# A change to a kernel

A Trainium2 kernel in raw Bass. Each change is traced through the code before it is run; then its result is given, and at the end why.

## The inputs

From the reference program:

~~~python
kernel_name = 'mk_adaln_ffn_d1_seqx_r8_1e8ca2'
~~~

The reference program's inputs, by name, type and shape:

~~~text
x: float32 [32, 32, 256]
itok_B_1_198: int32 [32]
L0_cond_weights: float32 [200, 32, 32]
L0_ffn_expert_bias: float32 [8]
L0_ffn_gate_w: float32 [8, 256]
L0_ffn_w1: float32 [8, 128, 256]
L0_ffn_w2: float32 [8, 256, 128]
L0_ffn_w3: float32 [8, 128, 256]
L0_ffn_sw1: float32 [128, 256]
L0_ffn_sw2: float32 [256, 128]
L0_ffn_sw3: float32 [128, 256]
~~~

## The kernel

This version passes the check below. Lines that stand in the diff are not repeated here, as marked.

~~~python
from contextlib import ExitStack
import concourse.bass as bass
# ... lines 3 to 8 stand in the diff
ACT = mybir.ActivationFunctionType
AX_X = mybir.AxisListType.X
P = 128
BATCH, CH, DIM = 32, 32, 256
KT = DIM // P
TOKENS = BATCH * CH
TILES = TOKENS // P
PER_TILE = P // CH
GROUPS = 2
GT = TOKENS // GROUPS
GTILES = TILES // GROUPS
EXPERTS = 8
# ... lines 21 to 28 stand in the diff
            return ctx.enter_context(nc.sbuf_tensor(name, shape, dt))
        def psum(name, shape):
            return ctx.enter_context(nc.psum_tensor(name, shape, F32))
        def sem(name):
            return ctx.enter_context(nc.semaphore(name))
        x_in = sb("x_in", [P, TILES, DIM])
        index_sb = sb("index_sb", [BATCH, 1], I32)
        cond_rows = sb("cond_rows", [BATCH, CH, CH])
# ... lines 37 to 44 stand in the diff
        xt_hi = sb("xt_hi", [P, KT, TOKENS], F32R)
        xt_lo = sb("xt_lo", [P, KT, TOKENS], F32R)
        w13_hi = [sb(f"w13_hi{i}", [P, W13], F32R) for i in range(2)]
        w13_lo = [sb(f"w13_lo{i}", [P, W13], F32R) for i in range(2)]
# ... lines 49 to 60 stand in the diff
        sa = [sb(f"sa{i}", [P, GT]) for i in range(2)]
        sbb = [sb(f"sb{i}", [P, GT]) for i in range(2)]
        silu = [sb(f"silu{i}", [P, GT]) for i in range(2)]
        hidden = [sb(f"hidden{i}", [P, GT]) for i in range(2)]
# ... lines 65 to 103 stand in the diff
        hidden_ready = sem("hidden_ready")
        hid_hi_ready = sem("hid_hi_ready")
        hid_lo_ready = sem("hid_lo_ready")
        summed = sem("summed")
        w13_hi_ready = sem("w13_hi_ready")
        w13_lo_ready = sem("w13_lo_ready")
        w2_hi_ready = sem("w2_hi_ready")
        w2_lo_ready = sem("w2_lo_ready")
# ... lines 112 to 137 stand in the diff
                    sp.dma_start(out[:, m, g * GT:(g + 1) * GT],
                                 result[:, m, g * GT:(g + 1) * GT]).then_inc(out_stored, 16)
            sp.wait_ge(out_stored, 16 * GROUPS * KT)
        @block.gpsimd
        def _(pool):
            pool.wait_ge(index_loaded, 16)
# ... lines 144 to 297 stand in the diff
                dve.wait_ge(hid_hi_ready, n - 1)
# ... lines 299 to 359 stand in the diff
                        if m == 0 and i == 2:
                            pe.wait_ge(hid_lo_ready, n + 1)
# ... lines 362 to 388 stand in the diff
    import concourse.bacc as bacc
    from concourse.bass_utils import run_bass_kernel_spmd
    x = np.asarray(x)
    x_tiles = x.reshape(TILES, P, DIM).transpose(1, 0, 2)
    residual = x.reshape(TOKENS, KT, P).transpose(2, 1, 0)
    def turned(w, sw):
        return np.concatenate([np.asarray(sw)[None], np.asarray(w)]).transpose(2, 0, 1)
    def halves(w):
        return w.reshape(KT, P, EXPERTS + 1, 1, HID).transpose(1, 2, 0, 3, 4)
    w13 = np.concatenate([halves(turned(L0_ffn_w1, L0_ffn_sw1)), halves(turned(L0_ffn_w3, L0_ffn_sw3))], axis=3)
    w2 = turned(L0_ffn_w2, L0_ffn_sw2)
    weights = np.concatenate([w13.reshape(P, EXPERTS + 1, W13), w2], axis=2)
    gate = np.asarray(L0_ffn_gate_w).T.reshape(KT, P, EXPERTS).transpose(1, 0, 2)
    arrays = {
        "x": x_tiles,
        "index": np.asarray(itok_B_1_198).reshape(BATCH, 1),
        "cond_w": np.asarray(L0_cond_weights).reshape(-1, CH * CH),
        "bias": np.asarray(L0_ffn_expert_bias),
        "gate": gate,
        "weights": weights,
        "residual": residual,
    }
    arrays = {name: np.ascontiguousarray(a) for name, a in arrays.items()}
    nc = bacc.Bacc("TRN2", target_bir_lowering=False, num_devices=1)
    args = [nc.dram_tensor(name, a.shape, mybir.dt.from_np(a.dtype), kind="ExternalInput").ap()
            for name, a in arrays.items()]
    scratch = nc.dram_tensor("scratch", (EXPERTS * TILES, P), F32, kind="Internal").ap()
    out = nc.dram_tensor("out", (P, KT, TOKENS), F32, kind="ExternalOutput").ap()
    adaln_ffn_kernel(nc, *args, scratch, out)
    got = run_bass_kernel_spmd(nc, [arrays], core_ids=[0]).results[0]["out"]
    return got.transpose(2, 1, 0).reshape(BATCH, CH, DIM)
~~~

## The check

Each version is built for the chip and then run in the instruction-level simulator with its race detector on. The run must end, and the outputs must be finite and agree with the reference within bounds. A version can fail by a data race, a semaphore race, a deadlock, NaN or inf, wrong values, a read of memory that it has not written, or a refusal by the build. The simulator fills memory that was never written with NaN and refuses most reads of bytes that still belong to an earlier tile. The race detector takes semaphore waits and drains, with what follows from them, as order. Queue order serves between TensorE's matmuls and transposes, except in the row-tile case below; on another engine it does not order a compute instruction's write after an earlier compute instruction's read, whatever the distance. It also counts as data races, when nothing orders them, two engines on one PSUM bank and 32-partition quadrant, reads included; two matmuls from different row tiles of one tiling mode into one bank and quadrant; and two Pool instructions in which different Q7 cores both read or both write the same 16 partitions, the cores being counted from each operand's start partition. A wait on an engine's compute instruction covers its earlier compute instructions. Most reads of SBUF or PSUM bytes last written under another tensor's name are refused, padding included.

## Change 1, to the kernel above

~~~diff
--- before.py
+++ after.py
@@ -3,6 +3,7 @@
 from concourse import mybir
 F32 = mybir.dt.float32
 F32R = mybir.dt.float32r
+BF16 = mybir.dt.bfloat16
 I32 = mybir.dt.int32
 U32 = mybir.dt.uint32
 ALU = mybir.AluOpType
@@ -21,8 +22,9 @@
 HID = 128
 W13 = KT * 2 * HID
 WCOLS = W13 + DIM
-STEPS = GROUPS * (EXPERTS + 1)
+PAIRS = EXPERTS // 2
 HBUFS = 4
+WARM_UP = 20
 def adaln_ffn_kernel(nc, x, index, cond_w, bias, gate, weights, residual, scratch, out):
     with ExitStack() as ctx:
         def sb(name, shape, dt=F32):
@@ -37,8 +39,9 @@
         cond_turned = sb("cond_turned", [CH, CH, BATCH])
         cond_diag = sb("cond_diag", [P, TILES, P])
         gate_in = sb("gate_in", [P, KT, EXPERTS])
-        gate_hi = sb("gate_hi", [P, KT, EXPERTS], F32R)
-        gate_lo = sb("gate_lo", [P, KT, EXPERTS], F32R)
+        gate_hi = sb("gate_hi", [P, KT, P], F32R)
+        gate_lo = sb("gate_lo", [P, KT, P], F32R)
+        logit_t = sb("logit_t", [EXPERTS, TOKENS])
         bias_sb = sb("bias_sb", [P, EXPERTS])
         w_in = sb("w_in", [P, EXPERTS + 1, WCOLS])
         residual_sb = sb("residual_sb", [P, KT, TOKENS])
@@ -49,12 +52,24 @@
         w2_hi = [sb(f"w2_hi{i}", [P, DIM], F32R) for i in range(2)]
         w2_lo = [sb(f"w2_lo{i}", [P, DIM], F32R) for i in range(2)]
         identity = sb("identity", [P, P])
-        earlier = sb("earlier", [P, EXPERTS, EXPERTS])
         score = sb("score", [P, TILES, EXPERTS])
         biased = sb("biased", [P, TILES, EXPERTS])
-        above = sb("above", [P, TILES, EXPERTS, EXPERTS])
-        tied = sb("tied", [P, TILES, EXPERTS, EXPERTS])
-        rank = sb("rank", [P, TILES, EXPERTS])
+        top = sb("top", [P, TILES, 8])
+        within = sb("within", [P, TILES, EXPERTS])
+        second = sb("second", [P, TILES, EXPERTS])
+        second_count = sb("second_count", [P, TILES, EXPERTS])
+        both = sb("both", [P, TILES])
+        served = sb("served", [P, TILES, EXPERTS])
+        eights = sb("eights", [P, 1])
+        falling_i = sb("falling_i", [1, EXPERTS], I32)
+        falling = sb("falling", [1, EXPERTS])
+        count8 = sb("count8", [1, EXPERTS])
+        key = sb("key", [1, EXPERTS])
+        key_sorted = sb("key_sorted", [1, EXPERTS])
+        used = sb("used", [1, EXPERTS])
+        unkeyed = sb("unkeyed", [1, EXPERTS])
+        order = sb("order", [1, 2 * EXPERTS], I32)
+        pairs = sb("pairs", [1, 1], I32)
         chosen = sb("chosen", [P, EXPERTS, TILES])
         chosen_t = sb("chosen_t", [EXPERTS * TILES, P])
         scale = sb("scale", [P, EXPERTS, TOKENS])
@@ -65,39 +80,48 @@
         hid_hi = [sb(f"hid_hi{i}", [P, GT], F32R) for i in range(HBUFS)]
         hid_lo = [sb(f"hid_lo{i}", [P, GT], F32R) for i in range(HBUFS)]
         result = sb("result", [P, KT, TOKENS])
-        warm = sb("warm", [P, 1])
+        warm = sb("warm", [P, GT], BF16)
         a_ps = [psum(f"a_ps{i}", [P, GT]) for i in range(2)]
         b_ps = [psum(f"b_ps{i}", [P, GT]) for i in range(2)]
         out_ps = [[psum(f"out_ps{m}{g}", [P, GT]) for g in range(GROUPS)] for m in range(KT)]
+        logit_ps = (a_ps[1], b_ps[1])
         score_ps = a_ps[1][:, 0:TILES * EXPERTS]
         chosen_ps = b_ps[1][0:EXPERTS * TILES, 0:P]
+        count_ps = a_ps[1][0:1, P:P + TILES * EXPERTS]
         index_loaded = sem("index_loaded")
         x_loaded = [sem(f"x_loaded{g}") for g in range(GROUPS)]
         gate_loaded = sem("gate_loaded")
         shared_loaded = sem("shared_loaded")
         routed_loaded = sem("routed_loaded")
         residual_loaded = sem("residual_loaded")
+        gather_started = sem("gather_started")
         cond_gathered = sem("cond_gathered")
+        warm_zeroed = sem("warm_zeroed")
         diag_zeroed = sem("diag_zeroed")
         cond_turned_ready = sem("cond_turned_ready")
         diag_ready = sem("diag_ready")
-        identity_blank = sem("identity_blank")
+        constants_blank = sem("constants_blank")
         constants_ready = sem("constants_ready")
         mixed_ready = sem("mixed_ready")
         xt_hi_ready = sem("xt_hi_ready")
         xt_lo_ready = sem("xt_lo_ready")
         gate_hi_ready = sem("gate_hi_ready")
         gate_lo_ready = sem("gate_lo_ready")
-        gate_done = sem("gate_done")
+        logit_done = sem("logit_done")
+        logit_t_ready = sem("logit_t_ready")
+        logit_turned = sem("logit_turned")
         score_ready = sem("score_ready")
         routing = sem("routing")
+        served_ready = sem("served_ready")
         chosen_ready = sem("chosen_ready")
         chosen_turned = sem("chosen_turned")
+        counted = sem("counted")
+        ordering = sem("ordering")
+        order_ready = sem("order_ready")
         chosen_t_ready = sem("chosen_t_ready")
         scale_written = sem("scale_written")
         scale_loaded = sem("scale_loaded")
         ab_ready = sem("ab_ready")
-        ab_used = sem("ab_used")
         sa_ready = sem("sa_ready")
         sb_ready = sem("sb_ready")
         silu_ready = sem("silu_ready")
@@ -112,26 +136,40 @@
         result_ready = sem("result_ready")
         out_stored = sem("out_stored")
         block = ctx.enter_context(nc.Block())
+        def pairs_to_run(engine):
+            engine.wait_ge(order_ready, 2)
+            return engine.value_load(pairs[0:1, 0:1], min_val=1, max_val=PAIRS)
+        def expert_of(engine, turn):
+            at = turn - 1
+            cell = order[0:1, at:at + 1] if isinstance(at, int) else order[0:1, bass.ds(at, 1)]
+            return engine.value_load(cell, min_val=0, max_val=EXPERTS - 1)
         @block.sync
         def _(sp):
             sp.dma_start(index_sb[:], index).then_inc(index_loaded, 16)
-            for g in range(GROUPS):
-                sp.dma_start(x_in[:, g * GTILES:(g + 1) * GTILES, :],
-                             x[:, g * GTILES:(g + 1) * GTILES, :]).then_inc(x_loaded[g], 16)
+            sp.dma_start(x_in[:, 0:GTILES, :], x[:, 0:GTILES, :]).then_inc(x_loaded[0], 16)
+            sp.wait_ge(gather_started, 1)
+            sp.dma_start(x_in[:, GTILES:TILES, :], x[:, GTILES:TILES, :]).then_inc(x_loaded[1], 16)
             sp.dma_start(gate_in[:], gate).then_inc(gate_loaded, 16)
             sp.dma_start(bias_sb[:], bias.partition_broadcast(P)).then_inc(gate_loaded, 16)
             sp.dma_start(w_in[:, 0, :], weights[:, 0, :]).then_inc(shared_loaded, 16)
-            half = EXPERTS // 2
-            for e in (1, 1 + half):
-                sp.dma_start(w_in[:, e:e + half, :], weights[:, e:e + half, :]).then_inc(routed_loaded, 16)
+            for e in (1, 1 + PAIRS):
+                sp.dma_start(w_in[:, e:e + PAIRS, :], weights[:, e:e + PAIRS, :]).then_inc(routed_loaded, 16)
+            sp.dma_start(residual_sb[:], residual).then_inc(residual_loaded, 16)
             sp.wait_ge(chosen_t_ready, 1)
             sp.dma_start(scratch, chosen_t[:]).then_inc(scale_written, 16)
+            rows = scratch.rearrange("(e t) c -> e (t c)", e=EXPERTS)
+            def load_scale(turn, cell):
+                e = expert_of(sp, turn)
+                sp.dma_start(scale[:, cell, :], rows[bass.ds(e, 1), :].to_broadcast([P, TOKENS])).then_inc(scale_loaded, 16)
+            running = pairs_to_run(sp)
             sp.wait_ge(scale_written, 16)
-            row = scratch.rearrange("r c -> (r c)")
-            for e in (0, half):
-                sp.dma_start(scale[:, e:e + half, :].rearrange("p e t -> p (e t)"),
-                             row[e * TOKENS:(e + half) * TOKENS].partition_broadcast(P)).then_inc(scale_loaded, 16)
-            sp.dma_start(residual_sb[:], residual).then_inc(residual_loaded, 16)
+            for turn in (1, 2):
+                load_scale(turn, turn - 1)
+            with sp.Fori(1, PAIRS) as i:
+                with sp.If(running > i):
+                    sp.wait_ge(scale_loaded, i * 32)
+                    for k in (1, 2):
+                        load_scale(i * 2 + k, bass.ds(i * 2 + (k - 1), 1))
             for g in range(GROUPS):
                 for m in range(KT):
                     sp.wait_ge(result_ready, g * KT + m + 1)
@@ -144,154 +182,194 @@
             pool.indirect_dma_start(
                 out=cond_rows[:].rearrange("b c d -> b (c d)"), out_offset=None,
                 in_=cond_w, in_offset=bass.IndirectOffsetOnAxis(ap=index_sb[:].bitcast(U32), axis=0),
+                engine_sem=gather_started,
             ).then_inc(cond_gathered, 16)
-            pool.memset(identity[:], 0.0).then_inc(identity_blank, 1)
-            pool.memset(earlier[:], 1.0).then_inc(identity_blank, 1)
-            pool.wait_ge(identity_blank, 2)
+            pool.memset(identity[:], 0.0).then_inc(constants_blank, 1)
+            pool.memset(within[:], 1.0).then_inc(constants_blank, 1)
+            pool.memset(eights[:], 8.0).then_inc(constants_ready, 1)
+            pool.memset(order[:], 0).then_inc(constants_ready, 1)
+            pool.iota(falling_i[:], pattern=[[-1, EXPERTS]], base=EXPERTS - 1,
+                      channel_multiplier=0).then_inc(constants_ready, 1)
+            pool.wait_ge(constants_blank, 2)
             pool.affine_select(out=identity[:], in_=identity[:], compare_op=ALU.not_equal, fill=1.0,
                                base=0, pattern=[[-1, P]], channel_multiplier=1).then_inc(constants_ready, 1)
-            pool.affine_select(out=earlier[:], in_=earlier[:], compare_op=ALU.is_gt, fill=0.0,
-                               base=0, pattern=[[1, EXPERTS], [-1, EXPERTS]],
-                               channel_multiplier=0).then_inc(constants_ready, 1)
-            def w13_low(e, slot, source):
-                pool.wait_ge(w13_hi_ready, e + 1)
+            pool.memset(within[:, :, 0:1], 0.0).then_inc(constants_ready, 1)
+            def w13_low(turn, slot, source):
+                pool.wait_ge(w13_hi_ready, turn + 1)
                 pool.tensor_tensor(w13_lo[slot][:], w_in[:, source, 0:W13], w13_hi[slot][:].bitcast(F32),
                                    ALU.subtract).then_inc(w13_lo_ready, 1)
-            def w2_low(e, slot, source):
-                pool.wait_ge(w2_hi_ready, e + 1)
+            def w2_low(turn, slot, source):
+                pool.wait_ge(w2_hi_ready, turn + 1)
                 pool.tensor_tensor(w2_lo[slot][:], w_in[:, source, W13:WCOLS], w2_hi[slot][:].bitcast(F32),
                                    ALU.subtract).then_inc(w2_lo_ready, 1)
+            def pair(turn):
+                first, then, next_ = (expert_of(pool, turn + k) for k in range(3))
+                w13_low(turn + 1, 0, bass.ds(then + 1, 1))
+                w2_low(turn, 1, bass.ds(first + 1, 1))
+                w13_low(turn + 2, 1, bass.ds(next_ + 1, 1))
+                w2_low(turn + 1, 0, bass.ds(then + 1, 1))
             w13_low(0, 0, 0)
-            w13_low(1, 1, 1)
             w2_low(0, 0, 0)
-            with pool.Fori(0, EXPERTS // 2 - 1) as i:
-                for k in (1, 2):
-                    e = i * 2 + k
-                    w13_low(e + 1, (k + 1) % 2, bass.ds(e + 1, 1))
-                    w2_low(e, k % 2, bass.ds(e, 1))
-            w13_low(EXPERTS, 0, EXPERTS)
-            w2_low(EXPERTS - 1, 1, EXPERTS - 1)
-            w2_low(EXPERTS, 0, EXPERTS)
+            running = pairs_to_run(pool)
+            w13_low(1, 1, bass.ds(expert_of(pool, 1) + 1, 1))
+            pair(1)
+            with pool.Fori(1, PAIRS) as i:
+                with pool.If(running > i):
+                    pair(i * 2 + 1)
         @block.scalar
         def _(act):
-            def w13_high(e, slot, source, reuse=True):
-                if reuse:
-                    act.wait_ge(ab_ready, (e - 2) * 4 + 4)
+            def w13_high(slot, source):
                 act.copy(w13_hi[slot][:], w_in[:, source, 0:W13]).then_inc(w13_hi_ready, 1)
-            def w2_high(e, slot, source, reuse=True):
-                if reuse:
-                    act.wait_ge(summed, (e - 2) * 4 + 4)
+            def w2_high(slot, source):
                 act.copy(w2_hi[slot][:], w_in[:, source, W13:WCOLS]).then_inc(w2_hi_ready, 1)
-            def silu_step(n, k, reuse=True):
+            def silu_step(n, k):
                 act.wait_ge(sa_ready, n - 1)
                 act.wait_ge(hidden_ready, n - 1)
                 act.activation(silu[k % 2][:], sa[k % 2][:], ACT.Silu).then_inc(silu_ready, 1)
-            def high_step(n, k, reuse=True):
+            def high_step(n, k):
                 act.wait_ge(hidden_ready, n + 1)
-                if reuse:
-                    act.wait_ge(summed, (n - HBUFS) * 2 + 2)
                 act.copy(hid_hi[k % HBUFS][:], hidden[k % 2][:]).then_inc(hid_hi_ready, 1)
             act.wait_ge(gate_loaded, 32)
-            act.copy(gate_hi[:], gate_in[:]).then_inc(gate_hi_ready, 1)
+            act.wait_ge(gate_hi_ready, 1)
+            act.copy(gate_hi[:, :, 0:EXPERTS], gate_in[:]).then_inc(gate_hi_ready, 1)
             act.wait_ge(shared_loaded, 16)
-            w13_high(0, 0, 0, reuse=False)
+            w13_high(0, 0)
+            w2_high(0, 0)
             for g in range(GROUPS):
                 act.wait_ge(mixed_ready, g + 1)
                 for m in range(KT):
                     act.copy(xt_hi[:, m, g * GT:(g + 1) * GT], out_ps[m][g][:]).then_inc(xt_hi_ready, 1)
-            act.wait_ge(gate_done, 1)
+            for g in range(GROUPS):
+                act.wait_ge(logit_done, g + 1)
+                act.copy(logit_t[:, g * GT:(g + 1) * GT], logit_ps[g][0:EXPERTS, :]).then_inc(logit_t_ready, 1)
+            act.wait_ge(logit_turned, 1)
             act.activation(score[:].rearrange("p t e -> p (t e)"), score_ps, ACT.Sigmoid).then_inc(score_ready, 1)
-            for n in range(GROUPS):
-                act.wait_ge(ab_ready, 2 * n + 1)
-                act.activation(silu[n][:], a_ps[n][:], ACT.Silu).then_inc(silu_ready, 1)
-                if n == 0:
-                    act.wait_ge(routed_loaded, 32)
-                    w13_high(1, 1, 1, reuse=False)
-                else:
-                    w2_high(0, 0, 0, reuse=False)
-                high_step(n, n, reuse=False)
+            act.wait_ge(ab_ready, 1)
+            act.activation(silu[0][:], a_ps[0][:], ACT.Silu).then_inc(silu_ready, 1)
             act.wait_ge(chosen_turned, 1)
             act.copy(chosen_t[:], chosen_ps).then_inc(chosen_t_ready, 1)
-            def expert(e, k, source13, source2, last=False):
-                n = e * 2
-                silu_step(n, 2 * k)
-                if not last:
-                    w13_high(e + 1, (k + 1) % 2, source13)
-                high_step(n, 2 * k)
-                silu_step(n + 1, 2 * k + 1)
-                w2_high(e, k % 2, source2)
-                high_step(n + 1, 2 * k + 1)
-            silu_step(2, 2)
-            w13_high(2, 0, 2)
-            high_step(2, 2, reuse=False)
-            silu_step(3, 3)
-            w2_high(1, 1, 1, reuse=False)
-            high_step(3, 3, reuse=False)
-            with act.Fori(0, EXPERTS // 2 - 1) as i:
-                for k in (2, 3):
-                    e = i * 2 + k
-                    expert(e, k, bass.ds(e + 1, 1), bass.ds(e, 1))
-            expert(EXPERTS, EXPERTS, None, EXPERTS, last=True)
+            high_step(0, 0)
+            running = pairs_to_run(act)
+            act.wait_ge(routed_loaded, 32)
+            w13_high(1, bass.ds(expert_of(act, 1) + 1, 1))
+            act.wait_ge(ab_ready, 3)
+            act.activation(silu[1][:], a_ps[1][:], ACT.Silu).then_inc(silu_ready, 1)
+            high_step(1, 1)
+            def pair(turn):
+                first, then, next_ = (expert_of(act, turn + k) for k in range(3))
+                n = turn * 2
+                silu_step(n, 2)
+                w13_high(0, bass.ds(then + 1, 1))
+                high_step(n, 2)
+                silu_step(n + 1, 3)
+                w2_high(1, bass.ds(first + 1, 1))
+                high_step(n + 1, 3)
+                silu_step(n + 2, 4)
+                w13_high(1, bass.ds(next_ + 1, 1))
+                high_step(n + 2, 4)
+                silu_step(n + 3, 5)
+                w2_high(0, bass.ds(then + 1, 1))
+                high_step(n + 3, 5)
+            pair(1)
+            with act.Fori(1, PAIRS) as i:
+                with act.If(running > i):
+                    pair(i * 2 + 1)
         @block.vector
         def _(dve):
+            dve.memset(warm[:], 0.0).then_inc(warm_zeroed, 1)
             dve.memset(cond_diag[:], 0.0).then_inc(diag_zeroed, 1)
+            dve.memset(gate_hi[:].bitcast(F32), 0.0).then_inc(gate_hi_ready, 1)
+            dve.memset(gate_lo[:].bitcast(F32), 0.0).then_inc(gate_lo_ready, 1)
             dve.wait_ge(cond_gathered, 16)
             dve.transpose(cond_turned[:], cond_rows[:].rearrange("b c d -> b d c")).then_inc(cond_turned_ready, 1)
             dve.wait_ge(cond_turned_ready, 1)
             dve.wait_ge(diag_zeroed, 1)
-            for j in range(PER_TILE):
-                dve.tensor_copy(cond_diag[j * CH:(j + 1) * CH, :, j * CH:(j + 1) * CH],
-                                cond_turned[:].rearrange("c d (i j) -> c i d j", j=PER_TILE)[:, :, :, j]
-                                ).then_inc(diag_ready, 1)
-            dve.wait_ge(gate_hi_ready, 1)
-            dve.tensor_tensor(gate_lo[:], gate_in[:], gate_hi[:].bitcast(F32), ALU.subtract).then_inc(gate_lo_ready, 1)
+            turned = cond_turned[:].rearrange("c d (i j) -> c i d j", j=PER_TILE)
+            for g in range(GROUPS):
+                tiles = slice(g * GTILES, (g + 1) * GTILES)
+                for j in range(PER_TILE):
+                    dve.tensor_copy(cond_diag[j * CH:(j + 1) * CH, tiles, j * CH:(j + 1) * CH],
+                                    turned[:, tiles, :, j]).then_inc(diag_ready, 1)
+            dve.wait_ge(gate_hi_ready, 2)
+            dve.wait_ge(gate_lo_ready, 1)
+            dve.tensor_tensor(gate_lo[:, :, 0:EXPERTS], gate_in[:], gate_hi[:, :, 0:EXPERTS].bitcast(F32),
+                              ALU.subtract).then_inc(gate_lo_ready, 1)
+            dve.wait_ge(constants_ready, 5)
+            dve.tensor_copy(falling[:], falling_i[:]).then_inc(ordering, 1)
             for g in range(GROUPS):
                 for m in range(KT):
                     dve.wait_ge(xt_hi_ready, g * KT + m + 1)
                     dve.tensor_tensor(xt_lo[:, m, g * GT:(g + 1) * GT], out_ps[m][g][:],
                                       xt_hi[:, m, g * GT:(g + 1) * GT].bitcast(F32),
                                       ALU.subtract).then_inc(xt_lo_ready, 1)
+            steps = [0]
+            def then(instruction, done=None):
+                steps[0] += 1
+                instruction.then_inc(routing, 1)
+                dve.wait_ge(routing, steps[0])
+            grid = [P, TILES, EXPERTS]
+            highest, runner = top[:, :, 0:1], top[:, :, 1:2]
+            dve.wait_ge(score_ready, 1)
+            then(dve.tensor_tensor(biased[:], score[:],
+                                   bias_sb[:].rearrange("p (o e) -> p o e", o=1).to_broadcast(grid), ALU.add))
+            for t in range(TILES):
+                last = dve.max(top[:, t, :], biased[:, t, :])
+            then(last)
+            dve.tensor_tensor(second[:], biased[:], runner.to_broadcast(grid), ALU.is_equal).then_inc(routing, 1)
+            dve.tensor_tensor(both[:].rearrange("p (t o) -> p t o", o=1), highest, runner,
+                              ALU.is_equal).then_inc(routing, 1)
+            dve.tensor_tensor(served[:], biased[:], runner.to_broadcast(grid), ALU.is_gt).then_inc(routing, 1)
+            steps[0] += 3
+            dve.wait_ge(routing, steps[0])
+            then(dve.tensor_tensor_scan(second_count[:].rearrange("p t e -> p (t e)"),
+                                        within[:].rearrange("p t e -> p (t e)"),
+                                        second[:].rearrange("p t e -> p (t e)"), 0.0, ALU.mult, ALU.add))
+            then(dve.scalar_tensor_tensor(out=second_count[:], in0=second_count[:], scalar=-1.0,
+                                          in1=both[:].rearrange("p (t o) -> p t o", o=1).to_broadcast(grid),
+                                          op0=ALU.add, op1=ALU.is_le))
+            then(dve.tensor_tensor(second[:], second[:], second_count[:], ALU.mult))
+            dve.tensor_tensor(served[:], served[:], second[:], ALU.add).then_inc(served_ready, 1)
+            dve.wait_ge(served_ready, 1)
+            dve.tensor_tensor(chosen[:].rearrange("p e t -> p t e"), served[:], score[:],
+                              ALU.mult).then_inc(chosen_ready, 1)
+            def shared(n):
+                dve.wait_ge(ab_ready, 2 * n + 2)
+                dve.wait_ge(silu_ready, n + 1)
+                dve.tensor_tensor(hidden[n][:], silu[n][:], b_ps[n][:], ALU.mult).then_inc(hidden_ready, 1)
             def low_step(n, k):
                 dve.wait_ge(hid_hi_ready, n + 1)
                 dve.tensor_tensor(hid_lo[k % HBUFS][:], hidden[k % 2][:], hid_hi[k % HBUFS][:].bitcast(F32),
                                   ALU.subtract).then_inc(hid_lo_ready, 1)
-            dve.wait_ge(score_ready, 1)
-            dve.tensor_tensor(biased[:], score[:],
-                              bias_sb[:].rearrange("p (o e) -> p o e", o=1).to_broadcast([P, TILES, EXPERTS]),
-                              ALU.add).then_inc(routing, 1)
-            dve.wait_ge(routing, 1)
-            other = biased[:].rearrange("p t (o e) -> p t o e", o=1).to_broadcast([P, TILES, EXPERTS, EXPERTS])
-            own = biased[:].rearrange("p t (e o) -> p t e o", o=1).to_broadcast([P, TILES, EXPERTS, EXPERTS])
-            dve.tensor_tensor(above[:], other, own, ALU.is_gt).then_inc(routing, 1)
-            dve.tensor_tensor(tied[:], other, own, ALU.is_equal).then_inc(routing, 1)
-            dve.wait_ge(constants_ready, 2)
-            dve.wait_ge(routing, 3)
-            dve.tensor_tensor(tied[:], tied[:],
-                              earlier[:].rearrange("p (o e) f -> p o e f", o=1)
-                              .to_broadcast([P, TILES, EXPERTS, EXPERTS]), ALU.mult).then_inc(routing, 1)
-            dve.wait_ge(routing, 4)
-            dve.tensor_tensor(above[:], above[:], tied[:], ALU.add).then_inc(routing, 1)
-            dve.wait_ge(routing, 5)
-            dve.tensor_reduce(rank[:], above[:], AX_X, ALU.add).then_inc(routing, 1)
-            dve.wait_ge(routing, 6)
-            dve.scalar_tensor_tensor(out=chosen[:].rearrange("p e t -> p t e"), in0=rank[:], scalar=2.0,
-                                     in1=score[:], op0=ALU.is_lt, op1=ALU.mult).then_inc(chosen_ready, 1)
-            for n in range(GROUPS):
-                dve.wait_ge(ab_ready, 2 * n + 2)
-                dve.wait_ge(silu_ready, n + 1)
-                dve.tensor_tensor(hidden[n][:], silu[n][:], b_ps[n][:], ALU.mult).then_inc(hidden_ready, 1)
-                low_step(n, n)
-            def step(n, k, e, first=False):
-                g = k % 2
-                span = scale[:, e, g * GT:(g + 1) * GT]
-                if len(span.shape) == 3:
-                    span = span.rearrange("p o t -> p (o t)")
+            dve.wait_ge(counted, 1)
+            dve.tensor_reduce(count8[:], count_ps.rearrange("o (t e) -> o e t", e=EXPERTS), AX_X,
+                              ALU.add).then_inc(ordering, 1)
+            dve.wait_ge(ordering, 2)
+            dve.scalar_tensor_tensor(out=key[:], in0=count8[:], scalar=8.0, in1=falling[:],
+                                     op0=ALU.min, op1=ALU.add).then_inc(ordering, 1)
+            dve.wait_ge(ordering, 3)
+            dve.max(key_sorted[:], key[:]).then_inc(ordering, 1)
+            dve.wait_ge(ordering, 4)
+            dve.tensor_scalar(used[:], key_sorted[:], 7.5, None, ALU.is_gt).then_inc(ordering, 1)
+            dve.tensor_scalar(unkeyed[:], key_sorted[:], -1.0, 7.0, ALU.mult, ALU.add).then_inc(ordering, 1)
+            dve.wait_ge(ordering, 6)
+            dve.scalar_tensor_tensor(out=order[:, 0:EXPERTS], in0=used[:], scalar=8.0, in1=unkeyed[:],
+                                     op0=ALU.mult, op1=ALU.add).then_inc(order_ready, 1)
+            dve.tensor_reduce(count8[:, 0:1], used[:].rearrange("o (i k) -> o k i", k=2)[:, 0, :], AX_X,
+                              ALU.add).then_inc(ordering, 1)
+            dve.wait_ge(ordering, 7)
+            dve.tensor_copy(pairs[:], count8[:, 0:1]).then_inc(order_ready, 1)
+            shared(0)
+            low_step(0, 0)
+            shared(1)
+            low_step(1, 1)
+            running = pairs_to_run(dve)
+            def step(n, k, span, former=True):
                 dve.wait_ge(ab_ready, n * 2 + 1)
                 dve.wait_ge(silu_ready, n - 1)
                 dve.tensor_tensor(sa[k % 2][:], a_ps[k % 2][:], span, ALU.mult).then_inc(sa_ready, 1)
                 dve.wait_ge(ab_ready, n * 2 + 2)
                 dve.tensor_tensor(sbb[k % 2][:], b_ps[k % 2][:], span, ALU.mult).then_inc(sb_ready, 1)
-                if not first:
+                if former:
                     low_step(n - 1, k - 1)
                 dve.wait_ge(silu_ready, n + 1)
                 dve.wait_ge(sb_ready, n - 1)
@@ -299,61 +377,70 @@
                 dve.tensor_tensor(hidden[k % 2][:], silu[k % 2][:], sbb[k % 2][:],
                                   ALU.mult).then_inc(hidden_ready, 1)
             dve.wait_ge(scale_loaded, 32)
-            step(2, 2, 0, first=True)
-            step(3, 3, 0)
-            with dve.Fori(0, EXPERTS // 2 - 1) as i:
-                for k in range(4, 8):
-                    step(i * 4 + k, k, bass.ds(i * 2 + (k // 2 - 1), 1))
-            for n in (STEPS - 2, STEPS - 1):
-                step(n, n, EXPERTS - 1)
-            low_step(STEPS - 1, STEPS - 1)
+            for n in range(2, 6):
+                step(n, n, scale[:, n // 2 - 1, n % 2 * GT:(n % 2 + 1) * GT], former=n > 2)
+            with dve.Fori(1, PAIRS) as i:
+                with dve.If(running > i):
+                    dve.wait_ge(scale_loaded, i * 32 + 32)
+                    for k in range(2, 6):
+                        span = scale[:, bass.ds(i * 2 + (k // 2 - 1), 1), k % 2 * GT:(k % 2 + 1) * GT]
+                        step(i * 4 + k, k, span.rearrange("p o t -> p (o t)"))
+            n = running * 4
+            low_step(n + 1, 1)
             dve.wait_ge(residual_loaded, 16)
             for g in range(GROUPS):
                 for m in range(KT):
-                    dve.wait_ge(summed, 2 * (STEPS - 2 + g) + m + 1)
+                    dve.wait_ge(summed, n * 2 + (2 * g + m + 1))
                     dve.tensor_tensor(result[:, m, g * GT:(g + 1) * GT], out_ps[m][g][:],
                                       residual_sb[:, m, g * GT:(g + 1) * GT], ALU.add).then_inc(result_ready, 1)
         @block.tensor
         def _(pe):
-            pe.wait_ge(diag_ready, PER_TILE)
+            pe.wait_ge(warm_zeroed, 1)
+            for _ in range(WARM_UP):
+                pe.matmul(a_ps[0][:], warm[:, 0:P], warm[:], start=True, stop=True)
             for g in range(GROUPS):
                 pe.wait_ge(x_loaded[g], 16)
+                pe.wait_ge(diag_ready, PER_TILE * (g + 1))
                 for t in range(g * GTILES, (g + 1) * GTILES):
                     for m in range(KT):
                         col = (t - g * GTILES) * P
                         last = pe.matmul(out_ps[m][g][:, col:col + P], x_in[:, t, m * P:(m + 1) * P],
                                          cond_diag[:, t, :], start=True, stop=True)
                 last.then_inc(mixed_ready, 1)
-            pe.wait_ge(gate_lo_ready, 1)
+            pe.wait_ge(gate_hi_ready, 2)
+            pe.wait_ge(gate_lo_ready, 2)
             for g in range(GROUPS):
                 pe.wait_ge(xt_hi_ready, KT * (g + 1))
                 pe.wait_ge(xt_lo_ready, KT * (g + 1))
-                for t in range(g * GTILES, (g + 1) * GTILES):
-                    passes = [(xv, gv, m) for m in range(KT)
-                              for xv, gv in ((xt_hi, gate_hi), (xt_hi, gate_lo), (xt_lo, gate_hi))]
-                    for i, (xv, gv, m) in enumerate(passes):
-                        last = pe.matmul(score_ps[:, t * EXPERTS:(t + 1) * EXPERTS], xv[:, m, t * P:(t + 1) * P],
-                                         gv[:, m, :], start=(i == 0), stop=(i == len(passes) - 1))
-            last.then_inc(gate_done, 1)
-            def up_step(n, k, e, slot):
+                passes = [(gv, xv, m) for gv, xv in ((gate_hi, xt_hi), (gate_lo, xt_hi), (gate_hi, xt_lo))
+                          for m in range(KT)]
+                for i, (gv, xv, m) in enumerate(passes):
+                    last = pe.matmul(logit_ps[g][:], gv[:, m, :], xv[:, m, g * GT:(g + 1) * GT],
+                                     start=(i == 0), stop=(i == len(passes) - 1))
+                last.then_inc(logit_done, 1)
+            pe.wait_ge(constants_ready, 5)
+            pe.wait_ge(logit_t_ready, GROUPS)
+            for t in range(TILES):
+                last = pe.transpose(score_ps[:, t * EXPERTS:(t + 1) * EXPERTS], logit_t[:, t * P:(t + 1) * P],
+                                    identity[0:EXPERTS, 0:EXPERTS])
+            last.then_inc(logit_turned, 1)
+            def up_step(turn, k, slot):
                 g = k % 2
-                if k >= 2:
-                    pe.wait_ge(hidden_ready if k < 4 else sb_ready, n - 1 if k < 4 else n - 3)
                 if g == 0:
-                    pe.wait_ge(w13_hi_ready, e + 1)
-                    pe.wait_ge(w13_lo_ready, e + 1)
+                    pe.wait_ge(w13_hi_ready, turn + 1)
+                    pe.wait_ge(w13_lo_ready, turn + 1)
                 for which, bank in enumerate((a_ps[k % 2], b_ps[k % 2])):
                     for m in range(KT):
                         col = (m * 2 + which) * HID
-                        for i, (wv, xv) in enumerate(((w13_hi[slot], xt_hi), (w13_hi[slot], xt_lo), (w13_lo[slot], xt_hi))):
-                            last = pe.matmul(bank[:], wv[:, col:col + HID], xv[:, m, g * GT:(g + 1) * GT],
+                        for i, (wv, xv) in enumerate(((w13_hi, xt_hi), (w13_hi, xt_lo), (w13_lo, xt_hi))):
+                            last = pe.matmul(bank[:], wv[slot][:, col:col + HID], xv[:, m, g * GT:(g + 1) * GT],
                                              start=(m == 0 and i == 0), stop=(m == KT - 1 and i == 2))
                     last.then_inc(ab_ready, 1)
-            def down_step(n, k, e, slot, first=False, final=False):
+            def down_step(turn, n, k, slot, first=False, final=False):
                 g = k % 2
                 if g == 0:
-                    pe.wait_ge(w2_hi_ready, e + 1)
-                    pe.wait_ge(w2_lo_ready, e + 1)
+                    pe.wait_ge(w2_hi_ready, turn + 1)
+                    pe.wait_ge(w2_lo_ready, turn + 1)
                 pe.wait_ge(hid_hi_ready, n + 1)
                 for m in range(KT):
                     for i, (wv, hv) in enumerate(((w2_hi, hid_hi), (w2_lo, hid_hi), (w2_hi, hid_lo))):
@@ -362,27 +449,35 @@
                         last = pe.matmul(out_ps[m][g][:], wv[slot][:, m * P:(m + 1) * P], hv[k % HBUFS][:],
                                          start=first and i == 0, stop=final and i == 2, skip_group_check=True)
                     last.then_inc(summed, 1)
-            up_step(0, 0, 0, 0)
-            pe.wait_ge(score_ready, 1)
-            up_step(1, 1, 0, 0)
-            pe.wait_ge(hidden_ready, 2)
+            up_step(0, 0, 0)
+            pe.wait_ge(served_ready, 1)
+            pe.matmul(count_ps, eights[:], served[:].rearrange("p t e -> p (t e)"), start=True,
+                      stop=True).then_inc(counted, 1)
             pe.wait_ge(chosen_ready, 1)
-            pe.wait_ge(constants_ready, 2)
             pe.transpose(chosen_ps, chosen[:].rearrange("p e t -> p (e t)"), identity[:]).then_inc(chosen_turned, 1)
-            up_step(2, 2, 1, 1)
-            down_step(0, 0, 0, 0, first=True)
             pe.wait_ge(chosen_t_ready, 1)
-            up_step(3, 3, 1, 1)
-            down_step(1, 1, 0, 0, first=True)
-            with pe.Fori(0, EXPERTS // 2 - 1) as i:
-                for k in range(4, 8):
-                    up_step(i * 4 + k, k, i * 2 + k // 2, (k // 2) % 2)
-                    down_step(i * 4 + (k - 2), k - 2, i * 2 + (k // 2 - 1), (k // 2 - 1) % 2)
-            for n in (STEPS - 2, STEPS - 1):
-                up_step(n, n, EXPERTS, 0)
-                down_step(n - 2, n - 2, EXPERTS - 1, 1)
-            for n in (STEPS - 2, STEPS - 1):
-                down_step(n, n, EXPERTS, 0, final=True)
+            pe.wait_ge(ordering, 2)
+            up_step(0, 1, 0)
+            for k in (0, 1):
+                down_step(0, k, k, 0, first=True)
+            running = pairs_to_run(pe)
+            for n in (2, 3):
+                up_step(1, n, 1)
+            for n in (4, 5):
+                pe.wait_ge(sb_ready, n - 3)
+                up_step(2, n, 0)
+                down_step(1, n - 2, n - 2, 1)
+            with pe.Fori(1, PAIRS) as i:
+                with pe.If(running > i):
+                    turn = i * 2 + 1
+                    for k in range(2, 6):
+                        n = i * 4 + k
+                        pe.wait_ge(sb_ready, n - 3)
+                        up_step(turn + (k // 2 - 1), k, k // 2 % 2)
+                        down_step(turn + (k // 2 - 2), n - 2, k - 2, (k // 2 - 1) % 2)
+            n = running * 4
+            for g in range(GROUPS):
+                down_step(running * 2, n + g, g, 0, final=True)
 def kernel(x, itok_B_1_198, L0_cond_weights, L0_ffn_expert_bias, L0_ffn_gate_w, L0_ffn_w1, L0_ffn_w2, L0_ffn_w3,
            L0_ffn_sw1, L0_ffn_sw2, L0_ffn_sw3):
     import numpy as np
~~~

### Trace

1. Hunks in order.
- BF16, `PAIRS = 4` and `WARM_UP = 20` are added, and STEPS goes.
- `gate_hi/gate_lo` widen to `[P, KT, P]`. `logit_t`, routing tiles and the `order`/`pairs` integers are new; `above`, `tied`, `rank` and `earlier` go.
- PSUM aliases: `logit_ps` on `a_ps[1]`/`b_ps[1]`, `count_ps` on `a_ps[1]` columns 128..191.
- Semaphores for logits, counts, ordering and warm-up are new; `ab_used` goes.
- SP: gated second x load, residual load earlier, per-expert scale loads.
- Pool, ScalarE, VectorE, TensorE: expert order read at run time, `Fori(1, PAIRS)` with `If(running > i)`, reuse waits removed, new logit path and routing.

2. Space. Additions are about 4 KiB (`logit_t`), 2 KiB of gate growth and 1 KiB of warm; `above`, `tied` and `earlier` free 4.25 KiB. The large tiles total near 160 KiB of about 208. PSUM stays at eight banks. Closed.

3. Front end. TensorE waits `warm_zeroed` before reading `warm`. The warm-up writes `a_ps[0]`, which nobody reads before `up_step(0, 0, 0)` restarts it. VectorE increments `diag_ready` four times per half, and the group-g matmuls wait `PER_TILE * (g + 1)`: 4, then 8. Half 1 copies touch tiles 4..7 while TensorE reads 0..3, so they are disjoint. SP's wait on `gather_started` depends on Pool, which waits only for `index_loaded`, issued earlier. That `engine_sem` raises the semaphore at issue cannot be read from the printed lines.

4. Gate. VectorE's memset of `gate_hi` gives `gate_hi_ready` 1; ScalarE waits 1, copies, gives 2; VectorE waits 2 plus its own `gate_lo_ready` 1, giving `gate_lo_ready` 2. TensorE waits both at 2. Columns 8..127 are zeros, so every weight byte is written. `gate_in` reaches VectorE through ScalarE's `gate_loaded` 32.

5. Logits. Group 0 fills `a_ps[1]`, group 1 `b_ps[1]`. ScalarE copies partitions 0..7 after `logit_done` g+1, while TensorE is on the other bank. The transposes into `score_ps`, again in `a_ps[1]`, wait `logit_t_ready` 2. Each takes [8, 128] with an 8x8 identity and gives [128, 8] at column 8t: tile-major, as `score` is viewed. `constants_ready` has five Pool increments (eights, order, iota, identity, within) and the wait is 5. Closed.

6. Routing arithmetic. `within` is 0 at expert 0 of each tile and 1 elsewhere, so the scan restarts per tile. With distinct top two, `both` = 0 and the first element equal to the runner-up passes (count-1 <= 0). With a tied top, `is_gt` gives none and the first two equals pass. This is the old rank < 2 rule. `routing` goes 1, 2, 5, 6, 7, 8 with matching waits. `dve.max` signals only from the last tile, and that wait covers the earlier ones. Each max input has eight elements.

7. Expert order. Counts are multiples of 8; min 8 plus `falling` 7-e gives 15-e for used, 7-e for unused. Sorted, `unkeyed` is e-8 or e, and adding 8·used restores e. Used keys are at least 8, above 7.5. Summing `used` at positions 0, 2, 4, 6 gives ceil(used/2). `ordering` is 1 (falling), 2 (count8), 3, 4, 5 and 6, 7: every wait matches. `order[8]`, reached by turn 7+2, is Pool's zero, so it selects legal row 1 of `w_in`, and that prefetch is never multiplied. An odd used count adds an unused expert with scale 0, harmless.

8. Bank sharing at the routing point. The count matmul waits `served_ready`, after ScalarE's score read. The chosen transpose goes to `b_ps[1]`, while VectorE reads `a_ps[1]`. `up_step(0, 1, 0)` writes both only after `chosen_t_ready` 1 and `ordering` 2, so both readers are done. Deadlock? ScalarE needs `ab_ready` 1 and `chosen_turned`; neither depends on its later `high_step(0, 0)`. VectorE finishes `order_ready` before `shared(0)`. Closed.

9. First banks of routed work. `up_step(1, 2, 1)` lost its own wait. Before it, `down_step(0, 1, 1, 0)` waits `hid_hi_ready` 2, hence `hidden_ready` 2, hence every read of the four a/b banks. For n=4 the wait is `sb_ready` 1, the n=2 read; n=5 waits 2; in the loop n=6 waits 3. `sbb` follows `sa` on VectorE, so both banks are covered.

10. Does ScalarE overwrite weights in use? In pair(1), `w13_high(0, ...)` follows `silu_step(2)`: `sa_ready` 1 needs `ab_ready` 5, and matmuls complete in order, so up steps 0 and 1 are finished. `w13_high(1, ...)` follows `sa_ready` 3, hence `ab_ready` 9, past steps 2 and 3. `w2_high(0, ...)` follows `sa_ready` 4 and up step 5, issued after down step 2, so turn 0's downs are done. Pair(3): `w2_high(1)` follows up 7, after down 4, past downs 2 and 3. Pool writes the low halves only after the matching high counts, inheriting this order. Closed.

11. Hidden slots. k=2..5 maps to slots 2, 3, 0, 1 and n=4i+k agrees modulo 4. `high_step(n)` waits `hidden_ready` n+1, which needs up n, issued after down n-3, so down n-4 has read its slot. Does `hidden` overwrite what `low_step(n-2)` reads? `silu_step(n)` waits `sa_ready` n-1, an instruction after that low step, and VectorE waits its result. `sbb` reuse: `low_step(n-2)` waited on ScalarE's copy, which waited on hidden(n-2). Closed.

12. Progress and tail, running=1. Down 2 needs `hid_lo_ready` 3 from step 3; down 3 needs 4, given inside step 4 after up 4, already issued. The tail's n=4 needs w2 counts 3, given by pair(1); `low_step(5, 1)` supplies low 6. Result waits are `summed` 9..12, equal to 2n+2g+m+1. running=4: last turn 8, steps 16 and 17, sum 36. Skipped trips skip waits and increments on all engines alike.

13. Scale loads. The first pair fills cells 0 and 1; trip i waits `i * 32` before two more DMAs, so VectorE's `i * 32 + 32` cannot be met by mixed completions. Cells 2i, 2i+1 match k//2-1. `scratch` rows e·8+t flatten to row e of `rows`. In the loop the destination is [P, 1, TOKENS] against a [P, TOKENS] source: equal element counts, but the extra unit dimension in a DMA is not settled by the printed lines. The passing engine copies take such a view of `w_in`; for DMAs this stays an open builder risk, and the Trainium skill does not say.

14. Weighing. No ordering, count or value fault was found. The riskiest access is ScalarE overwriting `w13_hi`/`w2_hi` without its old waits, closed by `act.wait_ge(sa_ready, n - 1)` with TensorE completing in order. The remaining doubt is build acceptance of the loop's scale DMA and the run-time branches. The forecast is a pass.

Verdict before the run: it passes the check (chance of passing: 77 in 100).

### Result

The version passed the check.

## Why change 1 passed

A near version failed with a data race:

~~~text
PsumBankConflict: PSUM bank conflict (core 0): DVE READ(b_ps1) and the earlier PE WRITE(b_ps1) both use PSUM bank 3, partitions 0-31, and nothing orders them: the earlier instruction is PE instruction #70 and engine DVE is only synchronized with PE instructions through #69.
Prior Instruction I-1032 :  PE Matmult wait:S[chosen_ready]>=1 out=[dt.float32@b_ps1_set:[[512, 64], [1, 128]]] in=[dt.float32@identity_set:[[128, 128], [1, 128]], dt.float32@chosen_set:[[64, 128], [1, 64]]] start_tensor_calc=True stop_tensor_calc=True is_transpose=True tile_size=(128, 64) tile_position=(0, 0)  update:S[chosen_turned]++1
[cut]
~~~

From that version to this one:

~~~diff
--- before.py
+++ after.py
@@ -88,5 +88,5 @@
         score_ps = a_ps[1][:, 0:TILES * EXPERTS]
         chosen_ps = b_ps[1][0:EXPERTS * TILES, 0:P]
-        count_ps = b_ps[1][0:1, P:P + TILES * EXPERTS]
+        count_ps = a_ps[1][0:1, P:P + TILES * EXPERTS]
         index_loaded = sem("index_loaded")
         x_loaded = [sem(f"x_loaded{g}") for g in range(GROUPS)]
@@ -362,6 +362,7 @@
             low_step(0, 0)
             shared(1)
+            low_step(1, 1)
             running = pairs_to_run(dve)
-            def step(n, k, span, first=False):
+            def step(n, k, span, former=True):
                 dve.wait_ge(ab_ready, n * 2 + 1)
                 dve.wait_ge(silu_ready, n - 1)
@@ -369,5 +370,6 @@
                 dve.wait_ge(ab_ready, n * 2 + 2)
                 dve.tensor_tensor(sbb[k % 2][:], b_ps[k % 2][:], span, ALU.mult).then_inc(sb_ready, 1)
-                low_step(n - 1, k - 1)
+                if former:
+                    low_step(n - 1, k - 1)
                 dve.wait_ge(silu_ready, n + 1)
                 dve.wait_ge(sb_ready, n - 1)
@@ -377,5 +379,5 @@
             dve.wait_ge(scale_loaded, 32)
             for n in range(2, 6):
-                step(n, n, scale[:, n // 2 - 1, n % 2 * GT:(n % 2 + 1) * GT])
+                step(n, n, scale[:, n // 2 - 1, n % 2 * GT:(n % 2 + 1) * GT], former=n > 2)
             with dve.Fori(1, PAIRS) as i:
                 with dve.If(running > i):
~~~

The easiest break is the routing point, where TensorE runs the count matmul and then at once the transpose of `chosen`, while VectorE still reduces the counts. VectorE's `dve.wait_ge(counted, 1)` covers the count matmul and nothing later. The line that keeps it right is `count_ps = a_ps[1][0:1, P:P + TILES * EXPERTS]`: the reduce reads `a_ps[1]` and the transpose writes `b_ps[1]`. `up_step(0, 1, 0)`, which writes both banks, waits `chosen_t_ready` 1 and `ordering` 2, so both readers have finished.

In the near version `count_ps` lay in `b_ps[1]`. Its message names a VectorE read of `b_ps1` against instruction #70, the transpose, with VectorE synchronized only through #69. The read is likely the `count8` reduce, and #69 likely the count matmul. Disjoint columns do not help. The deciding rule is one bank and 32-partition quadrant for two engines; it comes from the message, and the Trainium skill's PSUM page agrees, reads included.

The other edits matter too. `down_step(0, 1, 1, 0)` needs `hid_lo_ready` 2 before `up_step(1, 2, 1)` gives `ab_ready` 5. With `low_step(1, 1)` inside `step(2, ...)`, behind its wait for `ab_ready` 5, that is a cycle. The version that passed issues it before `step`. The hang itself is not run: the race was reported first.

On a chip. No chip run of this version is shown, and a pass in the simulator leaves that open.

The trace in hindsight. The forecast was right. Step 8 decided it: "The chosen transpose goes to `b_ps[1]`, while VectorE reads `a_ps[1]`", with the two waits before `up_step(0, 1, 0)`. A gap remains: step 12 begins its progress check at down 2, so no step shows that down 1 gets `hid_lo_ready` 2 from a `low_step(1, 1)` placed ahead of any wait for `ab_ready` 5. Step 14 named the weight overwrite as riskiest; the neighbouring run failed at the count bank instead. The result settles, for the build and simulator, step 13's open doubt on the loop's scale DMA shape and step 14's on the run-time branches. Step 3's `engine_sem` timing rests on behaviour that is not printed; the run ended, so the wait was met.

To carry over. When a small result is placed in a shared PSUM bank, check that the next TensorE write to that bank and quadrant is ordered after the reader, whatever the columns. When the matmul order changes, follow each low-half count from its producer's earlier waits back to the matmul that needs it.
